# A change to a kernel

A Trainium2 kernel in raw Bass. Each change is traced through the code before it is run; then its result is given, and at the end why.

## The inputs

The reference program's inputs, by name, type and shape:

~~~text
x: float32 [32, 128, 256]
ctx_1024: float32 [32, 128, 256]
L0_attn_past_kv: float32 [16, 16, 16]
L0_attn_W_qkv: float32 [256, 768]
L0_attn_gn_weight: float32 [16]
L0_attn_gn_bias: float32 [16]
L0_xattn_Wq: float32 [256, 256]
L0_xattn_Wk: float32 [256, 256]
L0_xattn_Wv: float32 [256, 256]
L0_xattn_Wo: float32 [256, 256]
L0_xattn_bo: float32 [256]
L0_ffn_router_w: float32 [8, 256]
L0_ffn_w_fc: float32 [8, 256, 1024]
L0_ffn_b_fc: float32 [8, 1024]
L0_ffn_w_proj: float32 [8, 1024, 256]
L0_ffn_b_proj: float32 [8, 256]
~~~

## The kernel

This version passes the check below. Parts that the changes do not touch are left out, as marked.

~~~python
import concourse.bass as bass
from concourse import mybir
from contextlib import ExitStack
import numpy as np
B, T, C = 32, 128, 256
N_TOK = B * T
NH, HD = 16, 16
E, H = 8, 1024
P = 128
NCH = C // P
TW = 32
NT = P // TW
PAIR = TW // HD
HPT = NCH * PAIR
HC = H // P
SLOT = 256
HALVES = SLOT // P
ROW = C + 2
CAP = N_TOK + SLOT
EPS = 1e-5
SCALE = 1.0 / float(np.sqrt(HD))
CROSS = float(NH * HD)
# ... lines 23 to 30 stand in the diff
    def __init__(self, loop, k):
        self.n = ROUND * loop + k
        self.r = k % ROUND
        self.g = loop + k // ROUND
        self.fixed = isinstance(loop, int)
    def exists(self):
        return not self.fixed or 0 <= self.n < B
class Chain:
    def __init__(self, eng, sem, base):
        self.eng, self.sem, self.base, self.k = eng, sem, base, 0
    def link(self, ins, then=None):
        ins.then_inc(self.sem, 1)
        self.k += 1
        self.eng.wait_ge(self.sem, self.base + self.k)
        if then:
            then(self.eng)
def decoder_kernel(nc, x, turned, kv_blocks, w_qkv, gn_scale, gn_shift, wq_t, wk_t, wv_t, wo_t, bo,
# ... lines 48 to 51 left out
    ds = bass.ds
    ctx = ExitStack()
    with ctx:
# ... lines 55 to 57 left out
        def ab(name, shape, dt=f32):
            return attention.enter_context(nc.sbuf_tensor(name, shape, dt))
        def sem(name):
            return ctx.enter_context(nc.semaphore(name))
        sent = nc.dram_tensor("sent_rows", [E, CAP, ROW], f32, kind="Internal").ap()
        sent_flat = sent.rearrange("e r c -> (e r) c")
        total = nc.dram_tensor("residual_sum", [N_TOK + SLOT, C], f32, kind="Internal").ap()
        small = sb("small", [P, 2 * P + 32])
        bits = sb("bits", [P, BITS], bf16)
# ... lines 67 to 73 left out
        tab_i = sb("tab_i", [1, 4, E], i32)
        WROW = NCH * H + HC * C
        w_raw = sb("w_raw", [P, WROW])
        w_hi0 = sb("w_hi0", [P, WROW], f32r)
        w_lo0 = sb("w_lo0", [P, WROW], f32r)
# ... lines 79 to 85 stand in the diff
        half_neg = small[:, 2 * P + 25:2 * P + 29]
        own_head = [small[:, 2 * P + 29 + j:2 * P + 30 + j] for j in range(PAIR)]
        pad_row = small_c[:, 2 * P + 32:2 * P + 32 + HALVES * ROW].rearrange("p (h c) -> p h c", h=HALVES)
        before_b, ones_b = bits[:, 0:P], bits[:, P:2 * P]
        rows_t = [bits[:, (2 + b) * P:(3 + b) * P] for b in range(NT)]
        rows_s = [bits[:, (6 + b) * P:(7 + b) * P] for b in range(NT)]
        above, below = bits[:, 10 * P:10 * P + TW], bits[:, 10 * P + TW:10 * P + 2 * TW]
        wqk_s = ab("wqk_s", [P, NCH, 2 * C])
        wvr_s = ab("wvr_s", [P, NCH, C])
        wva_s = ab("wva_s", [P, NCH, C])
        wq_s = ab("wq_s", [P, NCH, C])
        wk_s = ab("wk_s", [P, NCH, C])
        wo_s = ab("wo_s", [P, NCH, C])
        bo_s = ab("bo_s", [P, C])
        rt_s = ab("rt_s", [P, NCH, E])
        kvb = ab("kvb", [P, NCH, P])
        gnw = ab("gnw", [P, C])
        gnb = ab("gnb", [P, C])
# ... lines 104 to 113 left out
        bits_f = staging[:, 0:BITS]
        kvb_raw = staging[:, 3 * 512:3 * 512 + C].rearrange("p (k n) -> p k n", k=NCH)
# ... lines 116 to 130 left out
        x1 = ab("x1", [P, C])
        x1_bo = [ab(f"x1_bo{i}", [P, C]) for i in range(4)]
# ... lines 133 to 140 stand in the diff
        attT = ab("attT", [P, NCH, T])
        l2st = ab("l2st", [P, 6])
# ... lines 143 to 145 left out
        x2T = ab("x2T", [P, NCH, T])
# ... lines 147 to 169 left out
        xs_hi = sb("xs_hi", [P, NCH, SLOT], f32r)
        xs_lo = sb("xs_lo", [P, NCH, SLOT], f32r)
        y_b = sb("y_b", [P, HALVES, C])
        y_w = sb("y_w", [P, HALVES, C])
        NLAST = N_TOK // (4 * P)
# ... lines 175 to 182 left out
        ps_s, (ps_prep, ps_y, bank_g, ps_f) = bank[0:NT], bank[NT:8]
        ps_g = bank_g[:, 0:C]
# ... lines 185 to 195 stand in the diff
            tab_chain counts_ready tab_ready raw_split raw_hi w_ready chain_first
            rows_turned rows_in xs_chain xs_ready fc_done h_done h_chain h_split
            y_done y_chain y_biased y_weighted meta_ready last_chain last_var last_rstd_raw last_rstd last_act last_dve out_stored
            passed""".split()
        s = {k: sem(k) for k in names}
        s_load = [sem(f"loaded{i}") for i in range(4)]
# ... lines 202 to 213 stand in the diff
            with eng.Fori(0, E // 2 - 1) as pair:
                for k in range(2):
# ... lines 216 to 218 left out
        def first(c, k):
            return c.fixed and c.n < k
# ... lines 221 to 228 stand in the diff
                for k in range(ROUND):
                    step(loop, k)
            for k in range(B - ROUND, B + DRAIN):
                step(0, k)
        def own_columns(v):
            head = v[:, 0, 0:HD]
            return bass.AP(head.tensor, head.offset,
# ... lines 236 to 247 stand in the diff
            def load(c):
                if not first(c, 4):
                    sp.wait_ge(s["xb_done"], c.n - 3)
                    apart(sp)
                    sp.wait_ge(s["prep_v"], c.n - 3)
                    apart(sp)
                sp.dma_start(xcT[c.r][:, :, :, :].rearrange("p a k t -> p (a k t)"),
                             turned[ds(c.n, 1), :, :].rearrange("b p n -> (b p) n")).then_inc(s_turned[c.r], 16)
                sp.dma_start(x_t[c.r][:, :], x[ds(c.n, 1), :, :].rearrange("b t c -> (b t) c"))\
                    .then_inc(s_load[c.r], 16)
            def store_total(c):
                sp.wait_ge(s["x2_done"], c.n + 1)
                apart(sp)
# ... lines 261 to 283 stand in the diff
                             w_fc[ds(e, 1), :, :].rearrange("e (k p) n -> p (e k) n", p=P))\
                    .then_inc(s_wraw, 16)
                sp.dma_start(w_raw[:, NCH * H:WROW].rearrange("p (k n) -> p k n", k=HC),
                             w_proj[ds(e, 1), :, :].rearrange("e (k p) n -> p (e k) n", p=P))\
                    .then_inc(s_wraw, 16)
            def step(loop, k):
# ... lines 290 to 292 left out
                if isinstance(loop, int) and k == LEAD - 1:
                    sp.dma_start(bfc_s[:, :, :], b_fc).then_inc(s["consts_expert"], 16)
                    sp.dma_start(bproj_s[:, :, :].rearrange("p e c -> p (e c)"),
                                 b_proj.rearrange("e c -> (e c)").partition_broadcast(P))\
                        .then_inc(s["consts_expert"], 16)
                    load_weights(0)
                if k == SPLIT + HC // SPLITS:
# ... lines 300 to 313 stand in the diff
                    apart(sp)
                    sp.dma_start(rows[:, :, :],
                                 sent[ds(e, 1), ds(j * SLOT, SLOT), :].rearrange("e (h p) c -> p (e h) c", p=P))\
                        .then_inc(s_rows, 16)
                if has_after:
                    sp.wait_ge(s["raw_split"], e + 2)
                    apart(sp)
                    load_weights(e + 2)
            experts(sp, expert)
            n_all = sp.value_load(tab_i[0:1, 3, 0:1], min_val=E, max_val=(2 * N_TOK) // SLOT + E)
            sp.wait_ge(s["rows_turned"], n_all + EVER)
            sp.wait_ge(s["meta_ready"], n_all + EVER)
            sp.dma_start(rows[:, :, :], sent[0, 0:SLOT, :].rearrange("(h p) c -> p h c", p=P)).then_inc(s_rows, 16)
            total_v = total[0:N_TOK, :].rearrange("(b p j) c -> b p j c", p=P, j=4)
            out_v = out.rearrange("b t c -> (b t) c").rearrange("(b p j) c -> b p j c", p=P, j=4)
            n_add = sp.value_load(tab_i[0:1, 3, 1:2], min_val=E, max_val=16 * ((2 * N_TOK) // SLOT + E))
            for half in range(HALVES):
                sp.wait_ge(s_added[half], n_add + 16 * EVER)
                apart(sp)
# ... lines 333 to 340 left out
        def _(pe):
            mm, tr = nc.tensor.matmul, nc.tensor.transpose
            def tile(r):
# ... lines 344 to 349 stand in the diff
                                  xcT[c.r][:, 0, k, :], start=(k == 0), stop=(k == NCH - 1))
                last.then_inc(s["prep_qk"], 1)
            def prep_kx(c):
# ... lines 353 to 358 stand in the diff
                                  xcT[c.r][:, 1, k, :], start=(k == 0), stop=(k == NCH - 1))
# ... lines 360 to 365 stand in the diff
                                  start=(k == 0), stop=(k == NCH - 1))
                last.then_inc(s["prep_v"], 1)
            def ret_scores(c):
                pe.wait_ge(s["qk_out"], c.n + 1)
                for k in range(NCH):
                    at = slice(k * PAIR * T, (k + 1) * PAIR * T)
                    for r in range(NT):
                        if k == 0 and not first(c, 1):
                            if first(c, 2):
                                pe.wait_ge(s["ret_decayed"], r + 1)
                            else:
                                pe.wait_ge(s["att_maxed"], 4 * (c.n - 2) + r + 1)
# ... lines 378 to 381 left out
                            last.then_inc(s["ret_scores"], 1)
# ... lines 383 to 393 stand in the diff
                        mm(ps_y[tile(r), at], kvb[:, k, tile(r)], qkT[:, 0, k, :], start=(k == 0), stop=False)
                    for j in range(PAIR):
                        for r in range(NT):
                            h = (k * NT + r) * PAIR + j
                            p_at = slice((k * PAIR + j) * T, (k * PAIR + j + 1) * T)
                            last = mm(ps_y[tile(r), at], v_ret[:, h, :], ret_p[:, r, p_at],
                                      start=False, stop=(k == NCH - 1 and j == PAIR - 1))
                last.then_inc(s["ret_done"], 1)
            def gn_mean(c):
                pe.wait_ge(s["y_sums"], c.n + 1)
                mm(ps_y[:, C:C + 2], stat_w, y_sums[:, :], start=True, stop=True).then_inc(s["gn_mean"], 1)
            def y_back(c):
                if not first(c, 1):
# ... lines 407 to 410 left out
            def x1_turn(c):
                pe.wait_ge(s["x1_done"], c.n + 1)
                for k in range(NCH):
                    last = tr(ps_g[:, k * P:(k + 1) * P], x1[:, k * P:(k + 1) * P], ident)
# ... lines 415 to 420 stand in the diff
                                  start=(k == 0), stop=(k == NCH - 1))
                last.then_inc(s["qx"], 1)
            def columns(r, b):
# ... lines 424 to 429 stand in the diff
                        for r in range(NT):
                            if k == 0 and j == 0:
                                if first(c, 1):
                                    pe.wait_ge(s["ret_decayed"], 4 + r + 1)
                                else:
                                    pe.wait_ge(s["att_exp"], 4 * (c.n - 1) + r + 1)
                            mm(ps_s[r][:, at], qx_own[c.r % 2][tile(r), k, j, :], kxT[c.r][tile(r), k, :],
                               start=(k == 0 and j == 0), stop=False)
                for b in range(NT):
                    for r in range(NT):
                        last = mm(columns(r, b), rows_t[b][tile(r), :],
                                  above[tile(r), :].unsqueeze(1).to_broadcast([TW, HPT, TW]),
                                  start=False, stop=(b == NT - 1))
# ... lines 443 to 449 stand in the diff
                    pe.wait_ge(s["o_out"], c.n)
                tr(ps_y[:, 0:T], row_max[:, :, :].rearrange("p r i -> p (r i)"), ident).then_inc(s["max_T"], 1)
            def att_scores(c):
                for k in range(NCH):
                    at = slice(k * PAIR * T, (k + 1) * PAIR * T)
                    for r in range(NT):
                        if k == 0 and (not c.fixed or c.n + 2 < B):
# ... lines 457 to 460 left out
                for b in range(NT):
                    for r in range(NT):
                        mm(columns(r, b), rows_s[b][tile(r), :],
                           below[tile(r), :].unsqueeze(1).to_broadcast([TW, HPT, TW]), start=False, stop=False)
                pe.wait_ge(s["max_out"], c.n + 1)
                for r in range(NT):
                    mm(ps_s[r][:, :], ones_f[tile(r), :], max_rows[tile(r), :, :].rearrange("p i t -> p (i t)"),
                       start=False, stop=True).then_inc(s["att_scores"], 1)
            def att_values(c):
                pe.wait_ge(s["att_exp"], 4 * (c.n + 1))
# ... lines 471 to 478 left out
                last.then_inc(s["att_done"], 1)
            def o_turn(c):
                pe.wait_ge(s["o_out"], c.n + 1)
# ... lines 482 to 485 left out
                last.then_inc(s["o_turned"], 1)
# ... lines 487 to 515 left out
            def step(loop, k):
# ... lines 517 to 522 left out
                run(att_scores, At(loop, k - 2))
# ... lines 524 to 529 left out
                run(max_scores, At(loop, k - 1))
                run(prep_qk, At(loop, k + 1))
                run(att_values, At(loop, k - 2))
# ... lines 533 to 544 stand in the diff
                    for half in range(HALVES):
                        last = tr(ps_xs[:, k * SLOT + half * P:k * SLOT + (half + 1) * P],
# ... lines 547 to 551 left out
            def expert(e, par, has_next, has_after):
                n_slots = pe.value_load(tab_i[0:1, 0, ds(e, 1)], min_val=1, max_val=N_TOK // SLOT)
                before = pe.value_load(tab_i[0:1, 1, ds(e, 1)], min_val=0, max_val=(2 * N_TOK) // SLOT + E)
                pe.wait_ge(s["w_ready"], HC * (e + 1))
                apart(pe)
                whi, wlo = w_hi[par], w_lo[par]
# ... lines 558 to 590 left out
                            turn_rows(g + 1)
            experts(pe, expert)
# ... lines 593 to 598 stand in the diff
                for j in range(PAIR):
                    last = A(q_own[:, :, j, :], ps_prep[:, 0:C].rearrange("p (k t) -> p k t", k=NCH), ACT.Copy,
                             scale=own_head[j])
                last.then_inc(s["qk_out"], 1)
            def kx_out(c):
                act.wait_ge(s["prep_kx"], c.n + 1)
                A(kxT[c.r][:, :, :].rearrange("p k t -> p (k t)"), ps_prep[:, 0:C], ACT.Copy)\
                    .then_inc(s["kx_out"], 1)
            def v_out(c):
                act.wait_ge(s["prep_v"], c.n + 1)
                A(own_columns(v_ret), ps_prep[:, 0:C].rearrange("p (g j d) -> p g j d", j=PAIR, d=HD), ACT.Copy)
                A(v_att[c.r][:, :, 0:HD], ps_prep[:, C:2 * C].rearrange("p (h d) -> p h d", d=HD), ACT.Copy)\
                    .then_inc(s["v_out"], 1)
            def y_out(c):
                act.wait_ge(s["ret_done"], c.n + 1)
                A(y_raw[:, :], ps_y[:, 0:C], ACT.Copy, accum_out=y_sums[:, 0:1])
                A(y_sq[:, :], ps_y[:, 0:C], ACT.Square, accum_out=y_sums[:, 1:2]).then_inc(s["y_sums"], 1)
            def x1_T_out(c):
                act.wait_ge(s["x1_T"], c.n + 1)
                A(x1T[:, :, :].rearrange("p k t -> p (k t)"), ps_g, ACT.Copy).then_inc(s["x1_T_out"], 1)
            def qx_out(c):
                act.wait_ge(s["qx"], c.n + 1)
                for j in range(PAIR):
# ... lines 622 to 631 stand in the diff
                A(att_p[:, r, :], ps_s[r][:, :], ACT.Exp, scale=SCALE).then_inc(s["att_exp"], 1)
            def o_out(c):
                act.wait_ge(s["att_done"], c.n + 1)
                A(att_o[:, :, :].rearrange("p i t -> p (i t)"), ps_y[:, :], ACT.Copy).then_inc(s["o_out"], 1)
            def att_back_out(c):
                act.wait_ge(s["att_back"], c.n + 1)
                A(attT[:, :, :].rearrange("p k t -> p (k t)"), ps_f[:, 0:C], ACT.Copy)\
                    .then_inc(s["att_back_out"], 1)
            def x2_T_out(c):
                act.wait_ge(s["x2_T"], c.n + 1)
                A(x2T[:, :, :].rearrange("p k t -> p (k t)"), ps_f[:, 0:C], ACT.Copy).then_inc(s["x2_T_out"], 1)
            def x2_again(c):
                act.wait_ge(s["x2_done"], c.n + 1)
                A(x2_row[c.r][1][:, 0:C], x2_row[c.r][0][:, 0:C], ACT.Copy).then_inc(s["x2_again"], 1)
            def gap_exp(c):
# ... lines 647 to 649 left out
                A(gap_e[:, :], gap[:, :], ACT.Exp).then_inc(s["gap_exp"], 1)
            PIECE = WROW // HC
            def split_hi(e, par, j):
# ... lines 653 to 655 left out
                A(w_hi[par][:, at], w_raw[:, at], ACT.Copy).then_inc(s["raw_hi"], 1)
            def step(loop, k):
# ... lines 658 to 661 left out
                for r in range(2):
                    run(att_exp, At(loop, k - 2), r)
                run(y_out, At(loop, k))
                for r in range(2, NT):
                    run(att_exp, At(loop, k - 2), r)
                run(kx_out, At(loop, k + 1))
                run(x2_T_out, At(loop, k - 3))
                run(gap_exp, At(loop, k - 4))
# ... lines 670 to 688 stand in the diff
            def xs_high(g):
                act.wait_ge(s["rows_turned"], g + 1 + EVER)
                apart(act)
                A(xs_hi[:, :, :].rearrange("p k t -> p (k t)"), ps_xs[:, :], ACT.Copy).then_inc(s["xs_chain"], 1)
            xs_high(0)
            def expert(e, par, has_next, has_after):
                n_slots = act.value_load(tab_i[0:1, 0, ds(e, 1)], min_val=1, max_val=N_TOK // SLOT)
                before = act.value_load(tab_i[0:1, 1, ds(e, 1)], min_val=0, max_val=(2 * N_TOK) // SLOT + E)
                def slot(g, split):
                    for j in range(HC):
# ... lines 699 to 704 left out
                        A(h_f[j % 2][:, :], ps_h[j % 4][:, 0:SLOT], ACT.Gelu_apprx_tanh,
                          bias=bfc_s[:, ds(e, 1), j:j + 1].rearrange("p e j -> p (e j)")
                          if not isinstance(e, int) else bfc_s[:, e, j:j + 1]).then_inc(s["h_done"], 1)
                        if split:
                            split_hi(e + 1, 1 - par, j)
                    xs_high(g + 1)
                slot(before, has_next)
# ... lines 712 to 715 left out
            for b in range(NLAST):
                act.wait_ge(s["last_rstd"], b + 1)
                for j in range(1, 4):
                    A(last_out[b][:, j, :], last_in[b][:, j, :], ACT.Identity, bias=last_nm[:, b, j:j + 1],
                      scale=last_rs[:, b, j:j + 1]).then_inc(s["last_act"], 1)
        @block.vector
        def _(dve):
# ... lines 723 to 740 stand in the diff
                dve.wait_ge(s["gn_rstd"], c.n + 1)
                dve.wait_ge(s["xb_done"], c.n + 1)
                dve.wait_ge(s["y_centred"], c.n + 1)
                ch = Chain(dve, s["ln1_chain"], LN1 * c.n)
                ch.link(V.scalar_tensor_tensor(out=x1_pre[:, :], in0=y_c[:, :], scalar=grstd[:, 0:1],
                                               in1=xb[:, :], op0=ALU.mult, op1=ALU.add))
                V.bn_stats(l1st[:, :], x1_pre[:, :]).then_inc(s["ln1_chain"], 1)
            def ln1_sum(c):
                dve.wait_ge(s["ln1_chain"], LN1 * c.n + 2)
                apart(dve)
# ... lines 751 to 759 left out
            def att_norm(c):
                dve.wait_ge(s["o_turned"], c.n + 1)
# ... lines 762 to 775 left out
            def ln2_norm(c):
                dve.wait_ge(s["ln2_rstd"], c.n + 1)
                if not first(c, 4):
                    dve.wait_ge(s_sent[c.r], 32 * c.g)
                    dve.wait_ge(s_total[c.r], 16 * c.g)
                V.tensor_scalar(x2_row[c.r][0][:, 0:C], x2_pre[:, :], l2mv[:, 0:1], l2rstd[:, 0:1],
                                ALU.subtract, ALU.mult).then_inc(s["x2_done"], 1)
# ... lines 783 to 785 left out
            def pick(c):
                dve.wait_ge(s["lg_out"], c.n + 1)
# ... lines 788 to 793 stand in the diff
                ch.link(V.tensor_tensor(hot[:, :, :], lanes8.unsqueeze(1).to_broadcast([P, 2, E]),
                                        top_f[:, :].unsqueeze(2).to_broadcast([P, 2, E]), ALU.is_equal))
                V.tensor_tensor(hot_b[:, :], hot[:, 0, :], hot[:, 1, :], ALU.add).then_inc(s["picked"], 1)
            def put(c):
# ... lines 798 to 801 left out
                ch.link(V.tensor_tensor(place2[:, :, :], hot[:, :, :],
                                        place[:, :].unsqueeze(1).to_broadcast([P, 2, E]), ALU.mult))
# ... lines 804 to 807 left out
            def split_lo(e, par, j):
                at = slice(j * PIECE, (j + 1) * PIECE)
                dve.wait_ge(s["raw_hi"], HC * e + j + 1)
                last = V.tensor_tensor(w_lo[par][:, at], w_raw[:, at], w_hi[par][:, at].bitcast(f32),
                                       ALU.subtract)
# ... lines 813 to 816 left out
            def step(loop, k):
# ... lines 818 to 823 left out
                run(gn_moments, At(loop, k))
                run(gn_centre, At(loop, k))
# ... lines 826 to 833 stand in the diff
                    for j in range(SPLITS):
                        split_lo(0, 0, SPLITS * (k - SPLIT) + j)
            V.memset(v_ret[:, :, :], 0.0)
# ... lines 837 to 849 stand in the diff
            steps(dve, step)
            ch = Chain(dve, s["tab_chain"], 0)
            row = tab_f
            V.memset(row[0:1, 3, :], 1.0)
            ch.link(V.tensor_tensor(row[0:1, 2, :], filled[0:1, :], region[0:1, :], ALU.subtract))
            V.tensor_copy(tab_i[0:1, 2, :], row[0:1, 2, :]).then_inc(s["counts_ready"], 1)
            ch.link(V.tensor_scalar(row[0:1, 0, :], row[0:1, 2, :], float(SLOT - 1), None, ALU.add))
            ch.link(V.tensor_copy(tab_i[0:1, 0, :], row[0:1, 0, :]))
            ch.link(V.tensor_scalar(tab_i[0:1, 1, :], tab_i[0:1, 0, :], SLOT.bit_length() - 1, None,
                                    ALU.logical_shift_right))
            ch.link(V.tensor_copy(row[0:1, 0, :], tab_i[0:1, 1, :]))
            ch.link(V.tensor_scalar(row[0:1, 0, :], row[0:1, 0, :], 1.0, None, ALU.max))
            ch.link(V.tensor_tensor_scan(row[0:1, 1, :], row[0:1, 3, :], row[0:1, 0, :], 0.0,
                                         ALU.mult, ALU.add))
# ... lines 864 to 867 left out
            V.tensor_copy(tab_i[0:1, 3, :], row[0:1, 3, :]).then_inc(s["tab_ready"], 1)
            dve.wait_ge(s["tab_ready"], 1)
            dve.sem_inc(s["chain_first"], 1)
            dve.wait_ge(s["consts_expert"], 16 * CONSTS_EXPERT)
# ... lines 872 to 883 left out
            def expert(e, par, has_next, has_after):
                n_slots = dve.value_load(tab_i[0:1, 0, ds(e, 1)], min_val=1, max_val=N_TOK // SLOT)
                before = dve.value_load(tab_i[0:1, 1, ds(e, 1)], min_val=0, max_val=(2 * N_TOK) // SLOT + E)
                def slot(g, split):
                    for j in range(HC):
# ... lines 889 to 893 left out
                        V.tensor_tensor(h_lo[j % 4][:, :], h_f[j % 2][:, :], h_hi[j % 4][:, :].bitcast(f32),
                                        ALU.subtract).then_inc(s["h_split"], 1)
# ... lines 896 to 928 left out
            def last_norm(b):
# ... lines 930 to 933 left out
                V.tensor_scalar(last_out[b][:, 0, :], last_in[b][:, 0, :], last_mv[:, b, 0, 0:1],
                                last_rs[:, b, 0:1], ALU.subtract, ALU.mult).then_inc(s["last_dve"], 1)
# ... lines 936 to 941 left out
        def _(pool):
            G = nc.gpsimd
            def xb_(c):
# ... lines 945 to 947 left out
                G.tensor_tensor(xb[:, :], x_t[c.r][:, :], gnb[:, :], ALU.add).then_inc(s["xb_done"], 1)
# ... lines 949 to 956 left out
            def shares(c):
                row1, row2 = x2_row[c.r]
                pool.wait_ge(s["gap_exp"], c.n + 1)
# ... lines 960 to 967 left out
            def rstd(c, out_ap, var_ap, wait, done):
                pool.wait_ge(s[wait], c.n + 1)
                G.tensor_tensor(out_ap, var_ap, half_neg[:, 0:1], ALU.pow).then_inc(s[done], 1)
            def x1_bo_(c):
# ... lines 972 to 974 left out
                G.tensor_tensor(x1_bo[c.r][:, :], x1[:, :], bo_s[:, :], ALU.add).then_inc(s["x1_bo_done"], 1)
            def send(c):
                pool.wait_ge(s["placed"], c.n + 1)
                apart(pool)
                pool.wait_ge(s["x2_again"], c.n + 1)
                apart(pool)
# ... lines 981 to 983 left out
            def step(loop, k):
# ... lines 985 to 987 left out
                run(shares, At(loop, k - 4))
# ... lines 989 to 996 stand in the diff
                G.dma_start(total[N_TOK + half * P:N_TOK + (half + 1) * P, :], pad_row[:, half, 0:C])\
                    .then_inc(s_added[half], 16 * EVER)
# ... lines 999 to 1005 stand in the diff
                before = pool.value_load(tab_i[0:1, 1, ds(e, 1)], min_val=0, max_val=(2 * N_TOK) // SLOT + E)
                with pool.Fori(0, n_slots) as i:
                    g = before + i
                    for half in range(HALVES):
                        pool.wait_ge(s["y_biased"], HALVES * g + half + 1 + EVER)
                        apart(pool)
                        pool.wait_ge(s_added[half], 16 * (g + EVER))
                        apart(pool)
                        G.tensor_scalar(y_w[:, half, :], y_b[:, half, :], meta[:, half, 0:1], None, ALU.mult)\
# ... lines 1015 to 1017 left out
                        apart(pool)
# ... lines 1019 to 1026 left out
def shape_constants():
    gamma = 1.0 - 2.0 ** (-5.0 - np.arange(NH, dtype=np.float64))
    t = np.arange(T)
    diff = t[None, :] - t[:, None]
    power = np.where(diff >= 0, gamma[:, None, None] ** np.maximum(diff, 0), 0.0)
    order = [(k * NT + r) * PAIR + j for r in range(NT) for k in range(NCH) for j in range(PAIR)]
    decay = np.ascontiguousarray(power[order].transpose(1, 0, 2)).astype(np.float32).reshape(P, NT, HPT * T)
    p = np.arange(P)
    small = np.zeros((P, 2 * P + 32 + HALVES * ROW), np.float32)
    small[:, 0:P] = np.eye(P)
# ... lines 1037 to 1043 stand in the diff
    small[:, 2 * P + 25:2 * P + 29] = -0.5
    for j in range(PAIR):
        small[:, 2 * P + 29 + j] = p % TW // HD == j
    for half in range(HALVES):
        small[:, 2 * P + 32 + half * ROW + C + 1] = N_TOK + half * P + p
    bits = np.zeros((P, BITS), np.float32)
    bits[:, 0:P] = p[:, None] < p[None, :]
    bits[:, P:2 * P] = 1.0
    q = p % TW
    for b in range(NT):
        at = slice((2 + b) * P, (3 + b) * P)
        bits[:, at] = (p[None, :] == TW * b + q[:, None]) & (q[:, None] < TW - 1)
        bits[q == TW - 1, at] = p < TW * b
# ... lines 1057 to 1065 left out
def kernel(**inputs):
# ... lines 1067 to 1078 left out
    decay, small, bits = shape_constants()
# ... lines 1080 to 1099 left out
~~~

## The check

Each version is built for the chip and then run in the instruction-level simulator with its race detector on. The run must end, and the outputs must be finite and agree with the reference within bounds. A version can fail by a data race, a semaphore race, a deadlock, NaN or inf, wrong values, a read of memory that it has not written, or a refusal by the build. The simulator fills memory that was never written with NaN and refuses most reads of bytes that still belong to an earlier tile.

## Change 1, to the kernel above

~~~diff
--- before.py
+++ after.py
@@ -23,8 +23,8 @@
 NEG = -1.0e30
 LEAD = 8
 ROUND = 4
-SPLIT = B + 1
-SPLITS = 4
+SPLIT = B - 4
+SPLITS = 2
 DRAIN = 4
 BITS = 10 * P + 2 * TW
 class At:
@@ -79,7 +79,8 @@
         decay = ab("decay", [P, NT, HPT * T])
         ident, stat_w = small[:, 0:P], small[:, P:2 * P]
         eps_c, minus_one, one_c, t_c = (small[:, 2 * P + i:2 * P + i + 1] for i in range(4))
-        slot_neg = [small[:, 2 * P + 4 + i:2 * P + 5 + i] for i in range(HPT)]
+        slot_rows = [small[:, 2 * P + 4 + i:2 * P + 5 + i] for i in range(HPT)]
+        low_rows = small[:, 2 * P + 31:2 * P + 32]
         region = small[:, 2 * P + 8:2 * P + 16]
         lanes8 = small[:, 2 * P + 16:2 * P + 24]
         lane = small[:, 2 * P + 24:2 * P + 25]
@@ -133,8 +134,10 @@
         x1T = ab("x1T", [P, NCH, T])
         qx_own = [ab(f"qx_own{i}", [P, NCH, PAIR, T]) for i in range(2)]
         row_max = ab("row_max", [P, NT, TW])
-        max_rows = ab("max_rows", [P, HPT, T])
-        ones_f = ab("ones_f", [P, T])
+        max_hi = ab("max_hi", [P, T], f32r)
+        max_part = ab("max_part", [P, T])
+        max_rows = ab("max_rows", [P, HPT, T], f32r)
+        ones_f = ab("ones_f", [P, T], f32r)
         att_o = ab("att_o", [P, HPT, T])
         rden = ab("rden", [P, HPT, NT])
         att_n = ab("att_n", [P, HPT, NT, HD])
@@ -185,11 +188,11 @@
         ps_h = bank[0:4]
         ps_out = bank[4:6]
         ps_xs = bank[6]
-        names = """consts_first consts consts_expert kvb_scaled zeroed cleared_first cleared
+        names = """got_small got_wqk got_wk got_wv got_decay got_mix got_gn got_late consts_expert kvb_scaled bits_out zeroed cleared_first cleared
             prep_qk qk_out prep_v v_out prep_kx kx_out
             ret_scores ret_decayed ret_done y_sums gn_mean gn_moments gn_chain gn_rstd y_back xb_done y_centred
             ln1_chain ln1_var ln1_rstd x1_done x1_bo_done x1_T x1_T_out qx qx_out
-            max_scores att_maxed max_T max_out att_scores att_exp att_done o_out o_turned
+            max_scores att_maxed max_twice max_T max_hi_out max_split max_out att_scores att_exp att_done o_out o_turned
             rden_done att_norm att_back att_back_out att_proj
             ln2_chain ln2_var ln2_rstd x2_done x2_again x2_T x2_T_out logits lg_out
             top_chain gap_done gap_exp picked ranked rank_read put_chain placed share_chain shared
@@ -202,12 +205,12 @@
         s_turned = [sem(f"turned_loaded{i}") for i in range(4)]
         s_sent = [sem(f"sent{i}") for i in range(4)]
         s_total = [sem(f"total_stored{i}") for i in range(4)]
-        s_pad = sem("pad_filled")
+        s_pad = [sem(f"pad_filled{par}") for par in range(2)]
         s_wraw = sem("weights_loaded")
         s_rows = sem("rows_loaded")
         s_added = [sem(f"rows_added{half}") for half in range(HALVES)]
         s_last = [sem(f"last_loaded{b}") for b in range(NLAST)]
-        CONSTS_FIRST, CONSTS, CONSTS_EXPERT = 6, 8, 2
+        CONSTS_EXPERT = 2
         EVER = 1
         GN, LN1, LN2, TOP, PUT, SHARE = 3, 3, 3, 4, 4, 3
         def experts(eng, body):
@@ -221,8 +224,10 @@
         def run(stage, c, *more):
             if c.exists():
                 stage(c, *more)
-        def steps(eng, step):
+        def steps(eng, step, between=None):
             step(0, -1)
+            if between:
+                between()
             for k in range(LEAD):
                 step(0, k)
             with eng.Fori(LEAD // ROUND, B // ROUND - 1) as loop:
@@ -236,12 +241,10 @@
                            [list(head.ap[0]), [PAIR * TW, NH // PAIR], [TW + HD, PAIR], [1, HD]])
         def apart(eng):
             eng.sem_inc(s["passed"], 1)
-        def pad_rows(eng, some):
-            eng.wait_ge(s["counts_ready"], 1)
-            for e in some:
-                cnt = eng.value_load(tab_i[0:1, 2, e:e + 1], min_val=0, max_val=N_TOK)
-                eng.dma_start(sent[e, ds(cnt, SLOT), :].rearrange("(h p) c -> p h c", p=P),
-                              pad_row).then_inc(s_pad, 16)
+        def pad_rows(eng, e, par):
+            cnt = eng.value_load(tab_i[0:1, 2, ds(e, 1)], min_val=0, max_val=N_TOK)
+            eng.dma_start(sent[ds(e, 1), ds(cnt, SLOT), :].rearrange("e (h p) c -> p (e h) c", p=P),
+                          pad_row).then_inc(s_pad[par], 16)
         block = ctx.enter_context(nc.Block())
         @block.sync
         def _(sp):
@@ -261,23 +264,12 @@
                 sp.dma_start(total[ds(c.n * T, T), :], x2_row[c.r][0][:, 0:C])\
                     .then_inc(s_total[c.r], 16)
             load(At(0, 0))
-            for dst, src in ((small[:, :], small_c[:, 0:2 * P + 32]),
-                             (wqk_s[:, :, :], w_qkv[:, 0:2 * C].rearrange("(k p) n -> p k n", p=P)),
-                             (wk_s[:, :, :], wk_t.rearrange("(k p) n -> p k n", p=P)),
-                             (wvr_s[:, :, :], w_qkv[:, 2 * C:3 * C].rearrange("(k p) n -> p k n", p=P)),
-                             (wva_s[:, :, :], wv_t.rearrange("(k p) n -> p k n", p=P)),
-                             (decay[:, :, :], decay_c)):
-                sp.dma_start(dst, src).then_inc(s["consts_first"], 16)
+            sp.dma_start(wqk_s[:, :, :], w_qkv[:, 0:2 * C].rearrange("(k p) n -> p k n", p=P))\
+                .then_inc(s["got_wqk"], 16)
+            sp.dma_start(decay[:, :, :], decay_c).then_inc(s["got_decay"], 16)
             load(At(0, 1))
-            for dst, src in ((kvb_raw, kv_blocks.rearrange("k p n -> p k n")),
-                             (gnw[:, :], gn_scale.partition_broadcast(P)),
-                             (gnb[:, :], gn_shift.partition_broadcast(P)),
-                             (bits_f, bits_c),
-                             (wq_s[:, :, :], wq_t.rearrange("(k p) n -> p k n", p=P)),
-                             (wo_s[:, :, :], wo_t.rearrange("(k p) n -> p k n", p=P)),
-                             (bo_s[:, :], bo.partition_broadcast(P)),
-                             (rt_s[:, :, :], router_t.rearrange("(k p) n -> p k n", p=P))):
-                sp.dma_start(dst, src).then_inc(s["consts"], 16)
+            sp.dma_start(bits_f, bits_c).then_inc(s["got_mix"], 16)
+            sp.dma_start(wo_s[:, :, :], wo_t.rearrange("(k p) n -> p k n", p=P)).then_inc(s["got_late"], 16)
             load(At(0, 2))
             def load_weights(e):
                 sp.dma_start(w_raw[:, 0:NCH * H].rearrange("p (k n) -> p k n", k=NCH),
@@ -300,14 +292,18 @@
                     sp.wait_ge(s["raw_split"], 1)
                     load_weights(1)
             steps(sp, step)
-            pad_rows(sp, range(0, E // 2))
-            sp.wait_ge(s_pad, 16 * E)
+            sp.wait_ge(s["counts_ready"], 1)
+            pad_rows(sp, 0, 0)
             for r in range(4):
                 sp.wait_ge(s_sent[r], 32 * (B // 4))
             sp.wait_ge(s["tab_ready"], 1)
             def expert(e, par, has_next, has_after):
                 n_slots = sp.value_load(tab_i[0:1, 0, ds(e, 1)], min_val=1, max_val=N_TOK // SLOT)
                 before = sp.value_load(tab_i[0:1, 1, ds(e, 1)], min_val=0, max_val=(2 * N_TOK) // SLOT + E)
+                if has_next:
+                    pad_rows(sp, e + 1, 1 - par)
+                sp.wait_ge(s_pad[par], 8 * (e - par) + 16)
+                apart(sp)
                 with sp.Fori(0, n_slots) as j:
                     sp.wait_ge(s["rows_turned"], before + j + EVER)
                     sp.wait_ge(s["meta_ready"], before + j + EVER)
@@ -344,6 +340,8 @@
                 return slice(r * TW, (r + 1) * TW)
             def prep_qk(c):
                 pe.wait_ge(s["kx_out"], c.n + 1)
+                if first(c, 1):
+                    pe.wait_ge(s["got_wqk"], 16)
                 for m in range(2 * NCH):
                     for k in range(NCH):
                         last = mm(ps_prep[:, m * P:(m + 1) * P], wqk_s[:, k, m * P:(m + 1) * P],
@@ -353,6 +351,8 @@
                 pe.wait_ge(s_turned[c.r], 16 * (c.g + 1))
                 if not first(c, 1):
                     pe.wait_ge(s["v_out"], c.n)
+                if first(c, 1):
+                    pe.wait_ge(s["got_wk"], 16)
                 for m in range(NCH):
                     for k in range(NCH):
                         last = mm(ps_prep[:, m * P:(m + 1) * P], wk_s[:, k, m * P:(m + 1) * P],
@@ -360,6 +360,8 @@
                 last.then_inc(s["prep_kx"], 1)
             def prep_v(c):
                 pe.wait_ge(s["qk_out"], c.n + 1)
+                if first(c, 1):
+                    pe.wait_ge(s["got_wv"], 32)
                 for i, w in enumerate((wvr_s, wva_s)):
                     for k in range(NCH):
                         last = mm(ps_prep[:, i * C:(i + 1) * C], xcT[c.r][:, i, k, :], w[:, k, :],
@@ -383,11 +385,13 @@
             def ret_values(c):
                 pe.wait_ge(s["ret_decayed"], 4 * (c.n + 1))
                 pe.wait_ge(s["v_out"], c.n + 1)
+                if first(c, 1):
+                    pe.wait_ge(s["kvb_scaled"], 1)
                 if not first(c, 1):
                     if first(c, 2):
                         pe.wait_ge(s["gn_moments"], 1)
                     else:
-                        pe.wait_ge(s["max_out"], c.n - 1)
+                        pe.wait_ge(s["max_split"], c.n - 1)
                 for k in range(NCH):
                     at = slice(k * T, (k + 1) * T)
                     for r in range(NT):
@@ -415,6 +419,8 @@
                 last.then_inc(s["x1_T"], 1)
             def qx(c):
                 pe.wait_ge(s["x1_T_out"], c.n + 1)
+                if first(c, 1):
+                    pe.wait_ge(s["got_late"], 64)
                 for m in range(NCH):
                     for k in range(NCH):
                         last = mm(ps_g[:, m * P:(m + 1) * P], wq_s[:, k, m * P:(m + 1) * P], x1T[:, k, :],
@@ -424,6 +430,8 @@
                 return ps_s[r][:, :].rearrange("p (h s) -> p h s", s=T)[:, :, tile(b)]
             def max_scores(c):
                 pe.wait_ge(s["qx_out"], c.n + 1)
+                if first(c, 1):
+                    pe.wait_ge(s["bits_out"], 1)
                 for k in range(NCH):
                     for j in range(PAIR):
                         at = slice((k * PAIR + j) * T, (k * PAIR + j + 1) * T)
@@ -443,7 +451,7 @@
                         if b == NT - 1:
                             last.then_inc(s["max_scores"], 1)
             def max_turn(c):
-                pe.wait_ge(s["att_maxed"], 4 * (c.n + 1))
+                pe.wait_ge(s["max_twice"], c.n + 1)
                 if first(c, 1):
                     pe.wait_ge(s["gn_moments"], 2)
                 else:
@@ -533,12 +541,10 @@
                 run(logits, At(loop, k - 3))
                 run(max_turn, At(loop, k - 1))
                 run(o_turn, At(loop, k - 2))
-            pe.wait_ge(s["consts_first"], 16 * CONSTS_FIRST)
-            pe.wait_ge(s["kvb_scaled"], 1)
-            pe.wait_ge(s["consts"], 16 * CONSTS)
-            pe.wait_ge(s["zeroed"], 1)
-            pe.wait_ge(s["cleared"], 1)
-            steps(pe, step)
+            def between():
+                pe.wait_ge(s["got_small"], 16)
+                pe.wait_ge(s["cleared"], 1)
+            steps(pe, step, between)
             def turn_rows(g):
                 pe.wait_ge(s_rows, 16 * (g + 1))
                 for k in range(NCH):
@@ -593,6 +599,18 @@
         @block.scalar
         def _(act):
             A = nc.scalar.activation
+            for dst, src, done in (
+                    (small[:, :], small_c[:, 0:2 * P + 32], "got_small"),
+                    (wk_s[:, :, :], wk_t.rearrange("(k p) n -> p k n", p=P), "got_wk"),
+                    (wvr_s[:, :, :], w_qkv[:, 2 * C:3 * C].rearrange("(k p) n -> p k n", p=P), "got_wv"),
+                    (wva_s[:, :, :], wv_t.rearrange("(k p) n -> p k n", p=P), "got_wv"),
+                    (kvb_raw, kv_blocks.rearrange("k p n -> p k n"), "got_mix"),
+                    (gnw[:, :], gn_scale.partition_broadcast(P), "got_gn"),
+                    (gnb[:, :], gn_shift.partition_broadcast(P), "got_gn"),
+                    (wq_s[:, :, :], wq_t.rearrange("(k p) n -> p k n", p=P), "got_late"),
+                    (bo_s[:, :], bo.partition_broadcast(P), "got_late"),
+                    (rt_s[:, :, :], router_t.rearrange("(k p) n -> p k n", p=P), "got_late")):
+                act.dma_start(dst, src).then_inc(s[done], 16)
             def qk_out(c):
                 act.wait_ge(s["prep_qk"], c.n + 1)
                 A(qkT[:, :, :, :].rearrange("p a k t -> p (a k t)"), ps_prep[:, :], ACT.Copy)
@@ -622,10 +640,13 @@
                     last = A(qx_own[c.r % 2][:, :, j, :], ps_g.rearrange("p (k t) -> p k t", k=NCH), ACT.Copy,
                              scale=own_head[j])
                 last.then_inc(s["qx_out"], 1)
+            def max_hi_out(c):
+                act.wait_ge(s["max_T"], c.n + 1)
+                A(max_hi[:, :], ps_y[:, 0:T], ACT.Copy).then_inc(s["max_hi_out"], 1)
             def max_out(c):
-                act.wait_ge(s["max_T"], c.n + 1)
+                act.wait_ge(s["max_split"], c.n + 1)
                 for i in range(HPT):
-                    last = A(max_rows[:, i, :], ps_y[:, 0:T], ACT.Copy, scale=slot_neg[i])
+                    last = A(max_rows[:, i, :], max_part[:, :], ACT.Copy, scale=slot_rows[i])
                 last.then_inc(s["max_out"], 1)
             def att_exp(c, r):
                 act.wait_ge(s["att_scores"], 4 * c.n + r + 1)
@@ -670,19 +691,23 @@
                 run(qk_out, At(loop, k + 1))
                 run(x2_again, At(loop, k - 3))
                 run(o_out, At(loop, k - 2))
+                run(max_hi_out, At(loop, k - 1))
                 run(max_out, At(loop, k - 1))
+                if isinstance(loop, int) and k == 0:
+                    bits_out()
                 if SPLIT <= k < SPLIT + HC // SPLITS:
                     for j in range(SPLITS):
                         split_hi(0, 0, SPLITS * (k - SPLIT) + j)
-            act.wait_ge(s["consts_first"], 16 * CONSTS_FIRST)
-            act.wait_ge(s["consts"], 16 * CONSTS)
-            A(bits[:, :], bits_f, ACT.Copy)
-            A(kvb[:, :, :], kvb_raw, ACT.Copy, scale=CROSS).then_inc(s["kvb_scaled"], 1)
-            act.wait_ge(s["cleared"], 1)
-            steps(act, step)
+            def between():
+                act.wait_ge(s["got_mix"], 32)
+                A(kvb[:, :, :], kvb_raw, ACT.Copy, scale=CROSS).then_inc(s["kvb_scaled"], 1)
+                act.wait_ge(s["cleared"], 1)
+            def bits_out():
+                A(bits[:, :], bits_f, ACT.Copy).then_inc(s["bits_out"], 1)
+            act.wait_ge(s["got_small"], 16)
+            steps(act, step, between)
             act.wait_ge(s["gap_exp"], B)
             A(gelu_warm[:, :], half_neg[:, 0:1], ACT.Gelu_apprx_tanh)
-            pad_rows(act, range(E // 2, E))
             act.wait_ge(s["consts_expert"], 16 * CONSTS_EXPERT)
             act.wait_ge(s["tab_ready"], 1)
             act.sem_inc(s["h_done"], EVER)
@@ -723,18 +748,29 @@
             V = nc.vector
             def ret_decay(c, r):
                 dve.wait_ge(s["ret_scores"], 4 * c.n + r + 1)
+                if r == 0 and first(c, 1):
+                    dve.wait_ge(s["got_decay"], 16)
                 V.tensor_tensor(ret_p[:, r, :], ps_s[r][:, :], decay[:, r, :], ALU.mult)\
                     .then_inc(s["ret_decayed"], 1)
             def att_max(c, r):
                 dve.wait_ge(s["max_scores"], 4 * c.n + r + 1)
                 V.reduce_max(row_max[:, r, 0:HPT], ps_s[r][:, :].rearrange("p (h s) -> p h s", s=T), AX.X)\
                     .then_inc(s["att_maxed"], 1)
+            def max_twice(c):
+                dve.wait_ge(s["att_maxed"], 4 * (c.n + 1))
+                V.tensor_copy(row_max[:, :, HPT:2 * HPT], row_max[:, :, 0:HPT]).then_inc(s["max_twice"], 1)
+            def max_split(c):
+                dve.wait_ge(s["max_hi_out"], c.n + 1)
+                V.scalar_tensor_tensor(out=max_part[:, :], in0=max_hi[:, :].bitcast(f32), scalar=low_rows,
+                                       in1=ps_y[:, 0:T], op0=ALU.mult, op1=ALU.subtract).then_inc(s["max_split"], 1)
             def gn_moments(c):
                 dve.wait_ge(s["gn_mean"], c.n + 1)
                 V.tensor_copy(gm[:, :], ps_y[:, C:C + 2]).then_inc(s["gn_moments"], 1)
             def gn_centre(c):
                 dve.wait_ge(s["gn_moments"], c.n + 1)
                 dve.wait_ge(s["y_back"], c.n + 1)
+                if first(c, 1):
+                    dve.wait_ge(s["got_gn"], 32)
                 V.scalar_tensor_tensor(out=y_c[:, :], in0=ps_g, scalar=gm[:, 0:1], in1=gnw[:, :],
                                        op0=ALU.subtract, op1=ALU.mult).then_inc(s["y_centred"], 1)
             def ln1_stats(c):
@@ -788,6 +824,8 @@
                 apart(dve)
                 ch = Chain(dve, s["top_chain"], TOP * c.n)
                 ch.link(V.max(top[:, :], lg[:, :]), apart)
+                if not first(c, 1):
+                    dve.wait_ge(s["gap_exp"], c.n)
                 V.tensor_tensor(gap[:, :], top[:, 1:2], top[:, 0:1], ALU.subtract).then_inc(s["gap_done"], 1)
                 ch.link(V.max_index(top_i[:, :], top[:, :], lg[:, :]))
                 ch.link(V.tensor_copy(top_f[:, :], top_i[:, 0:2]))
@@ -826,8 +864,10 @@
                 run(ln1_stats, At(loop, k))
                 for r in range(NT):
                     run(att_max, At(loop, k - 1), r)
+                run(max_twice, At(loop, k - 1))
                 run(ln1_sum, At(loop, k))
                 run(lg_out, At(loop, k - 3))
+                run(max_split, At(loop, k - 1))
                 run(att_norm, At(loop, k - 2))
                 run(ln1_norm, At(loop, k))
                 if SPLIT <= k < SPLIT + HC // SPLITS:
@@ -837,13 +877,12 @@
             for i in range(4):
                 V.memset(v_att[i][:, :, HD:TW], 0.0).then_inc(s["cleared_first"], 1)
             V.memset(row_max[:, :, :], 0.0)
-            V.memset(ones_f[:, :], 1.0)
+            V.memset(ones_f[:, :].bitcast(f32), 1.0)
             for i in range(4):
                 dve.wait_ge(s["cleared_first"], 4)
                 last = V.memset(v_att[i][:, :, HD:HD + 1], 1.0)
             last.then_inc(s["cleared"], 1)
-            dve.wait_ge(s["consts_first"], 16 * CONSTS_FIRST)
-            dve.wait_ge(s["consts"], 16 * CONSTS)
+            dve.wait_ge(s["got_small"], 16)
             V.tensor_copy(filled[:, :], region)
             V.tensor_copy(tok[:, :], lane).then_inc(s["zeroed"], 1)
             dve.wait_ge(s["zeroed"], 1)
@@ -989,8 +1028,9 @@
                 run(rstd, At(loop, k), l1rstd[:, :], l1var[:, :], "ln1_var", "ln1_rstd")
                 run(x1_bo_, At(loop, k))
                 run(send, At(loop, k - 4))
-            pool.wait_ge(s["consts_first"], 16 * CONSTS_FIRST)
-            pool.wait_ge(s["consts"], 16 * CONSTS)
+            pool.wait_ge(s["got_gn"], 32)
+            pool.wait_ge(s["got_small"], 16)
+            pool.wait_ge(s["got_late"], 64)
             pool.wait_ge(s["zeroed"], 1)
             steps(pool, step)
             for half in range(HALVES):
@@ -999,7 +1039,6 @@
             for r in range(4):
                 pool.wait_ge(s_sent[r], 32 * (B // 4))
                 pool.wait_ge(s_total[r], 16 * (B // 4))
-            pool.wait_ge(s_pad, 16 * E)
             pool.wait_ge(s["tab_ready"], 1)
             def expert(e, par, has_next, has_after):
                 n_slots = pool.value_load(tab_i[0:1, 0, ds(e, 1)], min_val=1, max_val=N_TOK // SLOT)
@@ -1037,7 +1076,8 @@
     small[:, P:2 * P] = 1.0 / (T * C)
     small[:, 2 * P:2 * P + 4] = EPS, -1.0, 1.0, float(T)
     for i in range(HPT):
-        small[:, 2 * P + 4 + i] = np.where(p % TW == i, -1.0, 0.0)
+        small[:, 2 * P + 4 + i] = (p % TW == i) | (p % TW == HPT + i)
+    small[:, 2 * P + 31] = p % TW >= HPT
     small[:, 2 * P + 8:2 * P + 16] = np.arange(E) * CAP
     small[:, 2 * P + 16:2 * P + 24] = np.arange(E)
     small[:, 2 * P + 24] = p
~~~

### Trace

1. The hunks in order.
 - Constants: `SPLIT = B - 4` = 28, `SPLITS = 2`.
 - `small`: `slot_neg` becomes `slot_rows`, and `low_rows` takes column 2P+31.
 - Buffers: `max_hi` and `max_part` are new; `max_rows` and `ones_f` become f32r.
 - Semaphores: eight `got_*`, `bits_out`, `max_twice`, `max_hi_out`, `max_split`, and two `s_pad`.
 - `steps` gains `between`. `pad_rows` handles one expert per call.
 - SP: fewer constant loads, and pads move into the expert loop.
 - PE: first-use waits; `ret_values` waits on `max_split`, `max_turn` on `max_twice`.
 - ACT: ten DMAs, `max_hi_out`, a new `max_out`, late `bits_out`.
 - DVE: `max_twice`, `max_split`, new waits, and a `gap_exp` wait in `pick`.
 - Pool: waits exchanged, the `s_pad` wait removed. Host: new `small` columns.

2. Columns of `small`. HPT = 4, so `slot_rows` covers 2P+4 to 2P+7. `own_head` takes 2P+29 and 2P+30, and `low_rows` takes 2P+31, the last of the 2P+32 that are loaded. Nothing overlaps.

3. Split schedule. HC // SPLITS = 4, so the splits run at k = 28 to 31, two pieces each, j = 0..7. The last Python range is 28..35 and the Fori uses k = 0..3, so each runs once. SP reloads `w_raw` at k = 32 after `raw_split` 1. The first load is issued at k = 7. `w_hi0` and `w_lo0` are `sb` buffers, not `ab`. On DVE `split_lo` ends the step; the printed ACT work ahead of `split_hi` needs only `max_split`, which DVE runs earlier in that step. No cycle appears.

4. Does ACT's `step(0, -1)` touch bytes DVE is still clearing? `cleared` is now awaited only in `between`, and `v_out` writes `v_ret`, which DVE memsets. `prep_v` waits `qk_out` c.n+1, so `v_out(c)` must follow `qk_out(c)` on ACT. The printed tail after `run(qk_out, At(loop, k + 1))` holds `x2_again`, `o_out`, `max_hi_out`, `max_out`, `bits_out` and the split, with no `v_out`. Hence `v_out(0)` cannot run at step -1 and comes after `between`. In step -1, `kx_out` and `qk_out` write `kxT`, `qkT` and `q_own`; `own_head` is covered by `got_small` 16.

5. First reads of constants.
 - `prep_kx` waits `got_wk` 16; `prep_qk` waits `got_wqk` 16; `prep_v` waits `got_wv` 32, two DMAs.
 - `ret_decay` at r = 0 waits `got_decay`; `gn_centre` waits `got_gn` 32; Pool also waits it for `gnb`.
 - `qx` waits `got_late` 64: `wo_s` from SP plus `wq_s`, `bo_s`, `rt_s` from ACT. Later PE readers of `wo_s` and `rt_s` follow on the same queue. Pool waits 64 for `bo_s`.
 - `ident` and `stat_w` follow PE's `got_small` in `between`.
 Every shared semaphore is awaited at its full sum, as the Trainium skill's DMA page requires: only the full count means that all data landed.

6. `bits` and `kvb`. ACT waits `got_mix` 32, one DMA from SP and one from ACT, then scales `kvb` and increments `kvb_scaled`; `ret_values` waits it at c = 0. `bits_out()` runs at the end of step 0 only, since k = 0 occurs once with an integer loop. `max_scores(0)` waits `bits_out` 1 before reading `rows_t`. What `staging` overlays is left out. The only suspicion is an early writer of those bytes during step 0; no printed line shows one.

7. The max path in values. Rows i = 0..3 of each 32 hold m, rows 4..7 the copy by `max_twice`, the others the memset zeros. `max_part = max_hi*low_rows - m`: it is -m in rows 0..3 and hi - m in rows 4..7. `max_out` scales by `slot_rows[i]`, keeping rows i and 4+i, rounded to f32r: -hi and -(m - hi). The matmul with `ones_f` sums them to about -m in every row. The values hold.

8. Operand rules. `max_split` has one PSUM tensor input, `ps_y`, beside SBUF `max_hi`, so it respects the PSUM page's limit of one; all start at partition 0. The f32r matmul has both operands f32r, K = 32, 512 columns, and each row tile writes its own bank `ps_s[r]`. `ones_f` is memset through a bitcast; 1.0 is exact. The Trainium skill does not say whether an f32r operand needs an f32r writer.

9. Reuse of `ps_y`. `max_turn(c)` writes it, ACT reads for `max_hi`, and DVE reads after `max_hi_out` c+1, so those two never meet on the bank. `ret_values(n)` waits `max_split` n-1, the max of n-2: n = 2 waits 1, n = 31 waits 30. For n = 1, `gn_moments` 1 suffices because `max_turn(0)` comes later in step 1. In the drain, `att_values(31)` waits `att_exp` 128, which follows `att_scores(31)`, `max_out` 32 and thus `max_split` 32.

10. Overwrite of `max_part`, `max_hi`, `max_rows`, `row_max`. The chain is `max_out(c)` to `att_scores(c)` to `att_exp(c)` to `max_scores(c+1)`, which waits `att_exp` 4(n-1)+r+1, then `att_max`, `max_twice`, `max_T`, `max_hi_out(c+1)`. Every writer of c+1 follows every reader of c. Each edge is a semaphore.

11. Can `max_split` on DVE block the cycle? It waits on ACT's `max_hi_out(k-1)`, hence PE's `max_turn(k-1)`, which needs `max_twice(k-1)` and `o_out`. DVE runs `max_twice` earlier in the same step, and `lg_out(k-3)` needs only logits issued before `max_turn`. `att_norm` comes after. The printed waits form no loop.

12. `pick`. `lg_out(k-3)` is late in the DVE step and `pick` is absent from the printed portion, so it sits early, for tile k-4. Its new wait asks for `gap_exp` of tile k-5, from ACT's previous step. It adds order only.

13. Pads. Expert 0 is padded with par 0. Expert e issues e+1 on the other semaphore, then waits 8(e-par)+16: e = 0 gives 16, e = 1 gives 16, e = 2 gives 32, e = 7 gives 64. Each par has four pads, sum 64. Pad e+2 is issued in expert e+1, after pad e was awaited, so one per semaphore is in flight. Addresses end at cnt + 256 ≤ CAP and belong to another expert than the one being read. Pool's dropped wait is carried by SP's wait before each load of `rows`.

14. Removed PE waits. `zeroed` covers `filled` and `tok`, which DVE fills; printed PE lines read neither. `row_max` and `ones_f` precede `cleared` on DVE, and PE waits it in `between`. Growth of SBUF is 1 KiB per partition; the total cannot be formed.

15. Forecast: no fault found. The riskiest new access is DVE's read of `ps_y` in `max_split`, closed by `pe.wait_ge(s["max_split"], c.n - 1)`. What remains open is the hidden base of `staging` and builder treatment of `ones_f`. The version is expected to pass.

Verdict before the run: it passes the check (chance of passing: 80 in 100).

### Result

The version passed the check. It also gave the right result on a Trainium2 chip.

## Why change 1 passed

A near version failed with a semaphore race:

~~~text
SemaphoreRace: SP (I-358) waits for semaphore $220 pad_filled >= 16, which can be met by SP (I-288) (incremented it to 16) and also by SP (I-354) (incremented it to 32): on hardware the wait may pass after either.
~~~

From that version to this one:

~~~diff
--- before.py
+++ after.py
@@ -206,5 +206,5 @@
         s_sent = [sem(f"sent{i}") for i in range(4)]
         s_total = [sem(f"total_stored{i}") for i in range(4)]
-        s_pad = sem("pad_filled")
+        s_pad = [sem(f"pad_filled{par}") for par in range(2)]
         s_wraw = sem("weights_loaded")
         s_rows = sem("rows_loaded")
@@ -242,8 +242,8 @@
         def apart(eng):
             eng.sem_inc(s["passed"], 1)
-        def pad_rows(eng, e):
+        def pad_rows(eng, e, par):
             cnt = eng.value_load(tab_i[0:1, 2, ds(e, 1)], min_val=0, max_val=N_TOK)
             eng.dma_start(sent[ds(e, 1), ds(cnt, SLOT), :].rearrange("e (h p) c -> p (e h) c", p=P),
-                          pad_row).then_inc(s_pad, 16)
+                          pad_row).then_inc(s_pad[par], 16)
         block = ctx.enter_context(nc.Block())
         @block.sync
@@ -294,5 +294,5 @@
             steps(sp, step)
             sp.wait_ge(s["counts_ready"], 1)
-            pad_rows(sp, 0)
+            pad_rows(sp, 0, 0)
             for r in range(4):
                 sp.wait_ge(s_sent[r], 32 * (B // 4))
@@ -302,6 +302,6 @@
                 before = sp.value_load(tab_i[0:1, 1, ds(e, 1)], min_val=0, max_val=(2 * N_TOK) // SLOT + E)
                 if has_next:
-                    pad_rows(sp, e + 1)
-                sp.wait_ge(s_pad, 16 * (e + 1))
+                    pad_rows(sp, e + 1, 1 - par)
+                sp.wait_ge(s_pad[par], 8 * (e - par) + 16)
                 apart(sp)
                 with sp.Fori(0, n_slots) as j:
~~~

The pad DMAs are where the near version broke. SP issues the pad for expert `e + 1` before it waits for the pad of expert `e`, so two pad DMAs can be in flight together. The near version counted both on one `s_pad`. Its wait `sp.wait_ge(s_pad, 16 * (e + 1))` asks for 16 at e = 0, and the message says that 16 can be met by I-288, which brought the semaphore to 16, and by I-354, which brought it to 32. Only `pad_rows` increments this semaphore, so I-288, the first increment, is the pad of expert 0, and I-354, the second, is that of expert 1.

The rule comes from the message and from the Trainium skill's DMA page: each engine posts its own +1, so two DMAs in flight on one semaphore can fill the count before the first has landed. The page asks for one semaphore per in-flight slot.

Here `s_pad = [sem(f"pad_filled{par}") for par in range(2)]` separates even and odd experts. Expert e + 2 is padded from body e + 1, after body e has passed `sp.wait_ge(s_pad[par], 8 * (e - par) + 16)`: 16, 16, 32, 32 and on to 64. Each semaphore therefore has one pad outstanding, and each wait one meaning.

The trace in hindsight. Step 13 decided it: it recounted the waits and found that "one per semaphore is in flight", which is what the near version lacked. Step 15 nevertheless named the `ps_y` read as the riskiest new access; the run of the near version points to the pads.

One false step: step 3 says that the printed ACT work ahead of `split_hi` "needs only `max_split`". `x2_again` stands there too and waits on `x2_done`, which DVE's `ln2_norm` increments, and `max_hi_out` waits on `max_T`. Since `split_lo` ends the DVE step, the finding that no cycle appears still stands.

Steps 4 and 12 place `v_out` and `pick` by their absence from printed lines. Step 6 leaves the base of `staging` open. The pass settles the build's acceptance of `ones_f`, and shows no fault from `staging`.

To carry over. When a DMA is prefetched one iteration ahead of the wait for the previous one, check that the two in flight do not count on one semaphore, and recount each semaphore's thresholds for the alternating slots.
